# A change to a kernel

A Trainium2 kernel in raw Bass. Each change is traced through the code before it is run; then its result is given, and at the end why.

## The inputs

From the reference program:

~~~python
kernel_name = 'mk_flamingo_gated_d2_seqx_r4_d26c5f'
~~~

The reference program's inputs, by name, type and shape:

~~~text
x: float32 [1, 2048, 256]
ctx_1024: float32 [1, 1601, 256]
mask_BxS2_bk0: bool [1, 1601]
g_xattn: float32 [2]
g_ffn: float32 [2]
L0_xattn_g1: float32 [256]
L0_xattn_b1: float32 [256]
L0_xattn_g2: float32 [256]
L0_xattn_b2: float32 [256]
L0_xattn_Wq: float32 [256, 1024]
L0_xattn_Wkv: float32 [256, 2048]
L0_xattn_Wout: float32 [1024, 256]
L0_ffn_router_w: float32 [256, 8]
L0_ffn_router_b: float32 [8]
L0_ffn_W1: float32 [8, 256, 128]
L0_ffn_b1: float32 [8, 128]
L0_ffn_W2: float32 [8, 128, 256]
L0_ffn_b2: float32 [8, 256]
L1_xattn_Wq: float32 [256, 256]
L1_xattn_bq: float32 [256]
L1_xattn_Wk: float32 [256, 256]
L1_xattn_bk: float32 [256]
L1_xattn_Wv: float32 [256, 256]
L1_xattn_bv: float32 [256]
L1_xattn_Wo: float32 [256, 256]
L1_xattn_bo: float32 [256]
L1_ffn_w_gate: float32 [1024, 256]
L1_ffn_w_up: float32 [1024, 256]
L1_ffn_w_down: float32 [256, 1024]
~~~

## The kernel

This version passes the check below. Parts that the changes do not touch are left out, as marked.

~~~python
import concourse.bass as bass
from concourse import mybir
from contextlib import ExitStack
FP32 = mybir.dt.float32
FP16 = mybir.dt.float16
BF16 = mybir.dt.bfloat16
ALU = mybir.AluOpType
ACT = mybir.ActivationFunctionType
AX = mybir.AxisListType
P = 128
D = 256
DC = D // P
TOK = 2048
NX = TOK // P
CTX = 1601
NCT = -(-CTX // P)
CTXP = NCT * P
CTX_LAST = CTX - (NCT - 1) * P
QB = 512
NU = TOK // QB
HALF = P // 2
# ... lines 22 to 29 left out
FF = 1024
ROUND = 1.5 * 2.0 ** 23
def wait(eng, sem, value):
    if not isinstance(value, int) or value > 0:
        eng.wait_ge(sem, value)
# ... lines 35 to 50 left out
def allocate(nc, ctx):
    m = Memory()
    def sb(name, shape, dt=FP32):
        return ctx.enter_context(nc.sbuf_tensor(name, shape, dt))
# ... lines 55 to 60 left out
    m.tg = sb("tanh_gates", [P, 4])
    m.slot = [ctx.enter_context(nc.psum_tensor(f"slot{n}", [P, 1024], FP32)) for n in range(2)]
    m.bank = [ctx.enter_context(nc.psum_tensor(f"bank{n}", [P, 512], FP32)) for n in range(2)]
    m.wide = ctx.enter_context(nc.psum_tensor("wide", [P, 1024], FP32))
    return m
def stage_setup(nc, m, x_in, gates_in):
    with Semaphores(nc, "setup") as sem, ExitStack() as ctx:
# ... lines 68 to 71 left out
        block = ctx.enter_context(nc.Block())
        @block.sync
        def _(sp):
            sp.dma_start(gates[:, :], gates_in[0:1, :].broadcast_to([P, 4])).then_inc(gates_sem, 16)
            sp.dma_start(m.x[:, :, :], x_in.rearrange("(t p) d -> p t d", p=P)).then_inc(x_in_sem, 16)
            sp.wait_ge(x_in_sem, 16)
        @block.gpsimd
        def _(pool):
            nc.gpsimd.memset(m.ident[:, :], 0.0).then_inc(zeroed, 1)
            pool.wait_ge(zeroed, 1)
            nc.gpsimd.affine_select(out=m.ident[:, :], in_=m.ident[:, :], compare_op=ALU.not_equal, fill=1.0,
                                    base=0, pattern=[[-1, P]], channel_multiplier=1)
        @block.scalar
        def _(act):
            act.wait_ge(gates_sem, 16)
            nc.scalar.activation(m.tg[:, :], gates[:, :], ACT.Tanh)
def stage_norm(nc, m, tag, src, nt, hi=None, lo=None, norms=1, affine=None, load=None, rows=None):
    groups = [list(range(a, min(a + 4, nt))) for a in range(0, nt, 4)] if rows is None else []
    with Semaphores(nc, tag) as sem, ExitStack() as ctx:
        def sb(name, shape, dt=FP32):
            return ctx.enter_context(nc.sbuf_tensor(f"{tag}_{name}", shape, dt))
        stats = sb("stats", [P, nt, 6])
# ... lines 94 to 105 stand in the diff
        n_load = 0
        if load is not None:
            n_load = 1 + (CTX_LAST < P)
        @block.sync
        def _(sp):
            if load is not None:
                full = (nt - 1) * P
                sp.dma_start(src[:, 0:nt - 1, :], load[0:full, :].rearrange("(t p) d -> p t d", p=P)).then_inc(loaded, 16)
                sp.wait_ge(padded, 1)
                sp.dma_start(src[0:CTX_LAST, nt - 1, :], load[full:full + CTX_LAST, :]).then_inc(loaded, 16)
            if affine is not None:
                sp.dma_start(gb[:, :, :], affine).then_inc(gb_loaded, 16)
        @block.vector
        def _(dve):
            nc.vector.memset(eps[:, :], EPS).then_inc(eps_set, 1)
# ... lines 121 to 142 stand in the diff
                    n = g * DC + c
                    dve.wait_ge(hi_done, n + 1)
                    nc.vector.tensor_tensor(lo[:, c, g * 512:g * 512 + w], y[:, n % 2, 0:w],
                                            hi[:, c, g * 512:g * 512 + w], ALU.subtract).then_inc(lo_done, 1)
# ... lines 147 to 155 stand in the diff
                w = len(tiles) * P
                for c in range(DC):
                    n = g * DC + c
                    act.wait_ge(turned, n + 1)
                    if n >= 2:
                        act.wait_ge(lo_done, n - 1)
                    if affine is None:
                        nc.scalar.activation(y[:, n % 2, 0:w], m.slot[n % 2][:, 0:w], ACT.Copy).then_inc(y_ready, 1)
                    else:
                        nc.scalar.activation(y[:, n % 2, 0:w], m.slot[n % 2][:, 0:w], ACT.Identity,
                                             bias=gb[:, 1, c:c + 1], scale=gb[:, 0, c:c + 1]).then_inc(y_ready, 1)
                    act.wait_ge(y_ready, n + 1)
                    nc.scalar.activation(hi[:, c, g * 512:g * 512 + w], y[:, n % 2, 0:w], ACT.Copy).then_inc(hi_done, 1)
# ... lines 169 to 175 stand in the diff
                        pe.wait_ge(y_ready, n - 1)
                    for j, t in enumerate(tiles):
                        last = nc.tensor.transpose(m.slot[n % 2][:, j * P:(j + 1) * P], xn[:, t, c * P:(c + 1) * P],
                                                   m.ident[:, :])
                    last.then_inc(turned, 1)
class Attention:
    def __init__(self, name, latents, head, heads, q_scale, biased, gate):
# ... lines 183 to 188 left out
        self.stacked = head < HALF
        self.q_scale = q_scale
        self.biased = biased
        self.gate = gate
        self.ring = 8 if self.stacked else 5
        self.nl = NX if latents else 0
        self.nt = self.nl + NCT
# ... lines 196 to 205 left out
        self.kparts = [(j * self.nt // n, (j + 1) * self.nt // n) for j in range(n)]
        self.pool_tiles = [t for t in range(self.nt) if t * 20 // 29 != (t + 1) * 20 // 29] if not self.stacked else []
        self.dve_tiles = [t for t in range(self.nt) if t not in self.pool_tiles] if not self.stacked else []
        if self.stacked:
            self.raw_at, self.den_after, self.att_at, self.out_after = 3, 4, 10, 14
# ... lines 211 to 217 stand in the diff
    MS = a.msteps
    G, PITCH, QW, NB, RP = a.heads, a.pitch, a.qblock, a.nblock, a.ring
    PAIRS = G // 2
# ... lines 221 to 223 left out
    with Semaphores(nc, a.name) as sem, ExitStack() as ctx:
        def sb(name, shape, dt=FP32):
            return ctx.enter_context(nc.sbuf_tensor(f"{a.name}_{name}", shape, dt))
# ... lines 227 to 239 left out
        qdiag = sb("q_diag", [P, TOK // QW, G, QW], FP16)
# ... lines 241 to 243 left out
        k_op = [[sb(f"k_op{h}{n}", [P, KEYS], FP16) for n in range(n_pass)] for h in range(G)]
        q_op = [[sb(f"q_op{h}{n}", [P, TOK], FP16) for n in range(n_pass)] for h in range(G)]
# ... lines 246 to 252 left out
        rden = sb("rden", [P, QB])
        att = sb("att", [P, QB])
        gated = sb("gated", [P, 2 * QB])
# ... lines 256 to 258 left out
        mbias = sb("mask_bias", [P, NT])
        if a.biased:
            qk_bias, bscale = sb("qk_bias", [P, 2]), sb("bias_scale", [P, 2])
            bv = sb("bv", [P, a.groups, P])
            bo = sb("bo", [P, D])
# ... lines 264 to 271 stand in the diff
        k_laid = [sem(f"k_laid{c}") for c in range(len(a.kparts))]
        q_laid = [sem(f"q_laid{u}") for u in range(NU)]
# ... lines 274 to 278 left out
        gated_ready, res_added = sem("gated_ready"), sem("res_added")
# ... lines 280 to 282 left out
        block = ctx.enter_context(nc.Block())
# ... lines 284 to 311 left out
        def y_before(it):
            return groups_before(it) if a.biased else it * NKQ
        @block.sync
        def _(sp):
# ... lines 316 to 321 stand in the diff
            sp.wait_ge(zeros_set, 1)
            def lay_q(u, i):
                wait(sp, scores_ready, i * STEPS + (u + 1) * NS if i is not None else 0)
                c = slice(u * QB, (u + 1) * QB)
                for h in range(G):
# ... lines 327 to 334 left out
                    for dst, src in parts:
                        sp.dma_start(dst, src).then_inc(q_laid[u], 16)
            def lay_shift(i, u):
                sp.wait_ge(shift_ready, i * NU + u + 1)
                for h in range(G):
                    dst = q_op[h][-1][HALF:HALF + 1, u * QB:(u + 1) * QB].rearrange("o (j q) -> o j q", q=QW)
                    sp.dma_start(dst, shift[:, h * QW:(h + 1) * QW]).then_inc(shift_laid, 16)
            def lay_k(n, i):
                lo, hi = a.kparts[n]
                wait(sp, scores_ready, i * STEPS + (NU - 1) * NS + hi * PAIRS if i is not None else 0)
                c = slice(lo * P, hi * P)
                for h in range(G):
# ... lines 347 to 354 left out
                    for dst, src in parts:
                        sp.dma_start(dst, src).then_inc(k_laid[n], 16)
            def group(i, last=False):
                if not last:
                    sp.wait_ge(w_split, i + 2)
                    sp.wait_ge(zeros_set, 1)
                    sp.dma_start(w_st[:, :], w_in[i + 2, :, :]).then_inc(w_loaded, 16)
                lay_shift(i, 1)
                sp.wait_ge(out_ready, place(i, 0))
                sp.wait_ge(zeros_set, 1)
                sp.dma_start(wo[:, :], wo_in[i, :, :]).then_inc(wo_loaded, 16)
# ... lines 366 to 379 left out
            sp.wait_ge(w_split, 1)
            sp.dma_start(w_st[:, :], w_in[1, :, :]).then_inc(w_loaded, 16)
# ... lines 382 to 385 left out
                lay_q(u, None)
            lay_shift(0, 0)
# ... lines 388 to 393 stand in the diff
                scale = wscale[:, 0:1].broadcast_to([P, 3 * DC * P])
                pool.wait_ge(w_loaded, n * 16 + 16)
                nc.gpsimd.tensor_tensor(w_hi[:, :], w_st[:, 0:3 * DC * P], scale, ALU.mult)
                if a.biased:
                    nc.gpsimd.tensor_tensor(qk_bias[:, :], w_st[:, 3 * DC * P:], bscale[:, :], ALU.mult)
                nc.gpsimd.tensor_tensor(w16[:, :], w_st[:, 0:3 * DC * P], scale, ALU.mult).then_inc(split16, 1)
                pool.wait_ge(split16, n + 1)
                nc.gpsimd.tensor_tensor(w_lo[:, :], w16[:, :], w_hi[:, :], ALU.subtract).then_inc(w_split, 1)
            def divide(i, u):
                pool.wait_ge(raw_ready, place(i, u))
                pool.wait_ge(inverted, place(i, u))
                nc.gpsimd.tensor_tensor(att[:, :], att[:, :], rden[:, :], ALU.mult).then_inc(att_ready, 1)
            def residual(i, u):
                pool.wait_ge(gated_ready, place(i, u))
                pool.wait_ge(res_added, place(i, u))
                o = (u - 1) % NU
                xs = m.x[:, 4 * o:4 * o + 4, :].rearrange("p t d -> p (t d)")
                nc.gpsimd.tensor_tensor(xs, gated[:, :], xs, ALU.add).then_inc(res_added, 1)
            def add(i, u, t):
# ... lines 413 to 423 left out
                nc.gpsimd.tensor_tensor(acc_p[:, u % 2, :], before, prob[:, k % RP, :], ALU.add).then_inc(added_p, 1)
            def group(i, last=False):
                for u in range(NU):
                    for t in range(NS):
# ... lines 428 to 434 left out
                        if t in a.pool_tiles:
                            add(i, u, t)
            nc.gpsimd.memset(wscale[:, :], WSCALE)
            if a.biased:
                nc.gpsimd.memset(bscale[:, 1:2], 1.0)
                nc.gpsimd.memset(bscale[:, 0:1], a.q_scale)
# ... lines 441 to 448 stand in the diff
            divide(a.groups, 0)
            residual(a.groups, 0)
        @block.scalar
        def _(act):
            def project_values(it):
                g0, y0 = groups_before(it), y_before(it)
                for n, tiles in enumerate(a.vgroups):
                    w = len(tiles) * P
                    act.wait_ge(proj_done, g0 + n + 1)
                    src = bank_of(n)[:, 0:w]
                    if a.biased:
                        act.wait_ge(y_used, y0 + n - RY + 1)
                        nc.scalar.activation(y[:, n % RY, 0:w], src, ACT.Copy, scale=1.0 / WSCALE).then_inc(proj_read, 1)
                    else:
                        dst = val[:, tiles[0]:tiles[-1] + 1, :].rearrange("p t c -> p (t c)")
                        nc.scalar.activation(dst, src, ACT.Copy, scale=1.0 / WSCALE).then_inc(proj_read, 1)
            def project_next(it, n0):
                g0, y0, yn = groups_before(it), y_before(it), n0 if a.biased else 0
                for j in range(NKQ):
                    n, b = n0 + j, (yn + j) % RY
                    w = a.kchunks[j][1] if j < NK else QB
                    act.wait_ge(proj_done, g0 + n + 1)
                    wait(act, y_used, y0 + yn + j - RY + 1)
                    src = bank_of(n)[:, 0:w]
                    scale = (1.0 if j < NK else a.q_scale) / WSCALE
                    if a.biased:
                        bias = qk_bias[:, 1:2] if j < NK else qk_bias[:, 0:1]
                        nc.scalar.activation(y[:, b, 0:w], src, ACT.Identity, bias=bias, scale=scale).then_inc(proj_read, 1)
                    else:
                        nc.scalar.activation(y[:, b, 0:w], src, ACT.Copy, scale=scale).then_inc(proj_read, 1)
            def take_raw(i, u):
                act.wait_ge(av_done, (i * NU + u) * NT + 1)
                nc.scalar.activation(att[:, :], m.bank[(u - 1) % 2][:, :], ACT.Copy).then_inc(raw_ready, 1)
            def gate_outputs(i, u, slot):
                act.wait_ge(out_ready, place(i, u))
                nc.scalar.activation(gated[:, :], m.slot[slot][:, :], ACT.Copy, scale=m.tg[:, a.gate:a.gate + 1]).then_inc(gated_ready, 1)
            def group(i, last=False):
# ... lines 486 to 489 left out
                for u in range(NU):
                    if u == NEXT_AT and not last:
                        project_next(i + 1, NV)
                    for t in range(NS):
# ... lines 494 to 499 left out
                        if k >= RP:
                            o = (k - RP) // PAIRS
                            act.wait_ge(av_done, i * TILES + o + 2)
                            for tiles, added in ((a.pool_tiles, added_p), (a.dve_tiles, added_v)):
                                if o % NT in tiles:
                                    act.wait_ge(added, summed(tiles, i, o // NT, max(tiles.index(o % NT), 1)))
# ... lines 506 to 513 stand in the diff
            take_raw(a.groups, 0)
            gate_outputs(a.groups, 0, 0)
        @block.vector
        def _(dve):
            chain = [0]
            link_sem = sem("dve_chain")
            def link(ins):
# ... lines 521 to 528 stand in the diff
                nc.vector.memset(ones[:, :], 1.0)
                nc.vector.memset(acc_v[:, 1, :], 1.0)
                nc.vector.memset(acc_p[:, 1, :], 1.0)
# ... lines 532 to 544 stand in the diff
            if a.biased:
                dve.wait_ge(bias_loaded, 32)
# ... lines 547 to 560 stand in the diff
                    w = len(tiles)
                    dve.wait_ge(proj_read, g0 + n + 1)
                    row = bv[:, group:group + 1, :] if isinstance(group, int) else bv[:, bass.ds(group, 1), :]
                    nc.vector.tensor_tensor(val[:, tiles[0]:tiles[-1] + 1, :],
                                            y[:, n % RY, 0:w * P].rearrange("p (t c) -> p t c", c=P),
                                            row.broadcast_to([P, w, P]), ALU.add).then_inc(y_used, 1)
            def project_next(it, n0):
                g0, yn = groups_before(it), n0 if a.biased else 0
                for c in range(len(a.kparts)):
                    wait(dve, k_laid[c], it * 16 * 3 * G)
                for j in range(NKQ):
                    key = j < NK
                    if not key:
                        wait(dve, q_laid[j - NK], it * 16 * 3 * G)
                    c0, w = a.kchunks[j][:2] if key else ((j - NK) * QB, QB)
                    hi, lo = (kn_hi, kn_lo) if key else (qn_hi, qn_lo)
# ... lines 577 to 580 left out
                    nc.vector.tensor_tensor(lo[:, c0:c0 + w], own, hi[:, c0:c0 + w], ALU.subtract).then_inc(y_used, 1)
                    if key and not a.kchunks[j][2]:
                        b0 = c0 - NL * P
                        km = kmask[:, b0:b0 + w]
                        nc.vector.scalar_tensor_tensor(km, hi[:, c0:c0 + w], k0[:, 0:1], valid[:, b0:b0 + w],
                                                       ALU.subtract, ALU.mult).then_inc(kmask_part, 1)
# ... lines 587 to 595 left out
            def max_step(unit, s):
                c, j = s // NB, s % NB
                w = a.mchunks[c][1]
                if s == 0:
                    wait(dve, neg_ready, unit)
                dve.wait_ge(max_ready, unit * MS + s + 1)
                nc.vector.reduce_max(part_max[:, j:j + 1, c], wide[s % 2][:, 0:w], AX.X).then_inc(max_used, 1)
# ... lines 603 to 609 left out
            def add(i, u, t):
# ... lines 611 to 621 left out
                nc.vector.tensor_tensor(acc_v[:, u % 2, :], before, prob[:, k % RP, :], ALU.add).then_inc(added_v, 1)
# ... lines 623 to 629 left out
            def group(i, last=False):
                project_values(i + 1, i)
                for u in range(NU):
# ... lines 633 to 636 left out
                    for t in range(NS):
# ... lines 638 to 644 left out
                        if not a.stacked:
                            if t:
                                add(i, u, t - 1)
                            elif u:
                                add(i, u - 1, NT - 1)
                    if finding:
                        max_of_unit(ahead(i, u))
# ... lines 652 to 657 stand in the diff
                    max_step(u, s)
                max_of_unit(u)
# ... lines 660 to 667 left out
        def _(pe):
            def project_values(it):
                g0 = groups_before(it)
                pe.wait_ge(w_split, it + 1)
                for n, tiles in enumerate(a.vgroups):
                    wait(pe, proj_read, g0 + n - 3 if n >= 4 else 0)
                    for z, t in enumerate(tiles):
                        src = (m.xh, m.xl) if t < NL else (m.ch, m.cl)
# ... lines 676 to 681 left out
            def project_next(it, n0):
                g0 = groups_before(it)
                wait(pe, w_split, 1 if n0 == 0 else 0)
                for j in range(NKQ):
                    n, key = n0 + j, j < NK
                    c0, w, tokens = a.kchunks[j] if key else ((j - NK) * QB, QB, True)
                    src = (m.xh, m.xl) if tokens else (m.ch, m.cl)
                    c1 = c0 if tokens else c0 - NL * P
                    wait(pe, proj_read, g0 + n - 3 if n >= 4 else 0)
                    for q, (wt, half) in enumerate([(w_hi, 0), (w_hi, 1), (w_lo, 0)]):
                        for c in range(DC):
                            ins = nc.tensor.matmul(bank_of(n)[:, 0:w], weights(wt, 1 if key else 0, c), src[half][:, c, c1:c1 + w],
                                                   start=(q == 0 and c == 0), stop=(q == 2 and c == DC - 1))
                    ins.then_inc(proj_done, 1)
            max_before = [None, None]
            def max_step(unit, s, u):
# ... lines 698 to 700 left out
                src = (kmask if masked else kn_hi)[:, first:first + w]
# ... lines 702 to 768 left out
            def group(i, last=False):
# ... lines 770 to 772 left out
                for u in range(NU):
# ... lines 774 to 780 left out
                    for t in range(NS):
# ... lines 782 to 799 left out
                            outputs(i, u, k % 2)
                            k += 1
# ... lines 802 to 809 stand in the diff
                if u:
                    turn(u)
# ... lines 812 to 818 left out
def stage_experts(nc, m, gate, rw_in, rb_in, w1_in, b1_in, w2_in, b2_in):
    NB = TOK // QB
    STEPS = NB * NE
    with Semaphores(nc, "moe") as sem, ExitStack() as ctx:
        def sb(name, shape, dt=FP32):
            return ctx.enter_context(nc.sbuf_tensor(f"moe_{name}", shape, dt))
# ... lines 825 to 840 left out
        routed, exp_done, dvec = sem("routed"), sem("exp_done"), sem("dve_chain")
# ... lines 842 to 847 left out
        block = ctx.enter_context(nc.Block())
# ... lines 849 to 855 left out
        def _(sp):
            sp.wait_ge(zeroed, 1)
            sp.dma_start(rw[:, :, :], rw_in.rearrange("(c p) e -> p c e", p=P)).then_inc(loaded, 16)
            sp.dma_start(b2[0:NE, :], b2_in).then_inc(loaded, 16)
            sp.dma_start(b1[:, :], b1_in).then_inc(loaded, 16)
            sp.dma_start(rb[:, :], rb_in[0:1, :].broadcast_to([P, NE])).then_inc(loaded, 16)
            for c in range(DC):
                sp.dma_start(w1[:, c, :, :], w1_in[:, c * P:(c + 1) * P, :].rearrange("e p f -> p e f")).then_inc(loaded, 16)
            sp.dma_start(w2[:, :, :], w2_in.rearrange("e f d -> f e d")).then_inc(loaded, 16)
        @block.gpsimd
        def _(pool):
            for n, (w, hi, lo, _) in enumerate(splits):
                pool.wait_ge(w_hi_done, 2 * n + 2)
                nc.gpsimd.tensor_tensor(flat(lo), flat(w), flat(hi), ALU.subtract).then_inc(w_ready, 1)
        @block.scalar
        def _(act):
            act.wait_ge(loaded, 16 * 7)
            for n, (w, hi, lo, s) in enumerate(splits):
                nc.scalar.activation(flat(w), flat(w), ACT.Copy, scale=s).then_inc(w_hi_done, 1)
                act.wait_ge(w_hi_done, 2 * n + 1)
                nc.scalar.activation(flat(hi), flat(w), ACT.Copy).then_inc(w_hi_done, 1)
            act.wait_ge(shifted, 1)
            nc.scalar.activation(flat(lg), flat(lg), ACT.Exp).then_inc(exp_done, 1)
            for g in range(NB):
                act.wait_ge(wt_turned, g + 1)
                nc.scalar.activation(wt_h[:, g * QB:(g + 1) * QB], sbank(g), ACT.Copy).then_inc(wt_read, 1)
            for n in range(STEPS):
                e = n % NE
                act.wait_ge(h_ready, n + 1)
                if n >= 2:
                    act.wait_ge(y_done, n - 1)
                nc.scalar.activation(h[:, n % 2, :], hbank(n), ACT.Gelu, bias=b1[:, e:e + 1], scale=1.0 / WSCALE).then_inc(h_done, 1)
                act.wait_ge(y_done, n + 1)
                if n >= 2:
                    act.wait_ge(step_used, n - 1)
                nc.scalar.activation(y_h[:, n % 2, :], y[:, n % 2, :], ACT.Copy).then_inc(yh_done, 1)
        @block.vector
        def _(dve):
            chain = [0]
            def link(ins):
                chain[0] += 1
                ins.then_inc(dvec, 1)
                dve.wait_ge(dvec, chain[0])
# ... lines 899 to 931 left out
            def residual(b):
                dve.wait_ge(step_used, (b + 1) * NE)
                for z in range(2):
                    xs = m.x[:, 4 * b + 2 * z:4 * b + 2 * z + 2, :].rearrange("p t d -> p (t d)")
                    ins = nc.vector.scalar_tensor_tensor(xs, obank(b, z), tgs[:, 0:1], xs, ALU.mult, ALU.add)
# ... lines 937 to 948 left out
        def _(pe):
# ... lines 950 to 1006 left out
            for n in range(STEPS):
                if n + 1 < STEPS:
                    if n >= 1:
# ... lines 1010 to 1043 stand in the diff
            def link(ins):
                chain[0] += 1
# ... lines 1046 to 1052 stand in the diff
            for t in range(NX):
                ins = nc.vector.tensor_reduce(amax[:, t:t + 1], xn[:, t, :], AX.X, ALU.max, apply_absolute_value=True)
            link(ins)
            link(nc.vector.tensor_scalar(amax[:, :], amax[:, :], 1e-5, None, ALU.max))
            link(nc.vector.reciprocal(ascale[:, :], amax[:, :]))
            nc.vector.tensor_scalar(ascale[:, :], ascale[:, :], 127.0, None, ALU.mult)
            link(nc.vector.tensor_scalar(adq[:, :], amax[:, :], 1.0 / 127.0, None, ALU.mult))
            dve.wait_ge(wmean_done, 1)
# ... lines 1061 to 1103 stand in the diff
                act.wait_ge(down_ready, t - 1)
            nc.scalar.activation(ht[:, t % 2, :, :].rearrange("p k q -> p (k q)"), m.wide[:, :], ACT.Copy).then_inc(ht_ready, 1)
        @block.scalar
        def _(act):
            act.wait_ge(scales_ready, 1)
            for t in range(NX):
                act.wait_ge(gate_ready, t + 1)
                if t >= 2:
                    act.wait_ge(h_done, t - 1)
                nc.scalar.activation(sg[:, t % 2, :], m.slot[0][:, :], ACT.Silu, scale=gs[:, t:t + 1]).then_inc(silu_done, 1)
                if t:
                    take_h(t - 1, act)
            take_h(NX - 1, act)
        @block.tensor
        def _(pe):
            pe.wait_ge(wsum_done, 1)
            nc.tensor.matmul(m.bank[0][:, 0:3], ones[:, :], wsum[:, :], start=True, stop=True).then_inc(wmean_done, 1)
            def turn_x(t):
                pe.wait_ge(xi_ready, t + 1)
                pe.wait_ge(scales_ready, 1) if t == 0 else pe.wait_ge(xt_ready, t)
                for c in range(DC):
                    ins = nc.tensor.transpose(m.bank[0][:, c * P:(c + 1) * P], xi[:, t % 2, c * P:(c + 1) * P], m.ident[:, :])
                ins.then_inc(xt_turned, 1)
            def gate_up(t):
                pe.wait_ge(xt_ready, t + 1)
                for n, (slot, used, ready) in enumerate(((m.slot[0], silu_done, gate_ready), (m.slot[1], h_done, up_ready))):
                    if t == 0:
                        pe.wait_ge(wq_done, n + 1)
                    else:
# ... lines 1133 to 1139 stand in the diff
                pe.wait_ge(hi_ready, t + 1)
                if t:
                    pe.wait_ge(ht_ready, t)
                for k in range(KF):
                    ins = nc.tensor.transpose(m.wide[:, k * P:(k + 1) * P], hh[:, t % 2, k * P:(k + 1) * P], m.ident[:, :])
                ins.then_inc(h_turned, 1)
            def down(t):
                pe.wait_ge(ht_ready, t + 1)
                if t == 0:
                    pe.wait_ge(wq_done, 3)
                else:
                    pe.wait_ge(x_done, t)
                for k in range(KF):
# ... lines 1153 to 1163 stand in the diff
    with Semaphores(nc, "context") as sem, ExitStack() as ctx:
        c32 = ctx.enter_context(nc.sbuf_tensor("ctx_t", [P, DC, CTXP], FP32))
# ... lines 1166 to 1168 left out
        block = ctx.enter_context(nc.Block())
        @block.sync
        def _(sp):
            sp.dma_start(c32[:, :, 0:CTX], ctxt_in.rearrange("(c p) t -> p c t", p=P)).then_inc(loaded, 16)
        @block.gpsimd
        def _(pool):
            nc.gpsimd.memset(c32[:, :, CTX:CTXP], 0.0).then_inc(padded, 1)
        @block.vector
        def _(dve):
            dve.wait_ge(loaded, 16)
            dve.wait_ge(padded, 1)
            for c in range(DC):
                nc.vector.tensor_copy(m.ch[:, c, :], c32[:, c, :]).then_inc(hi_done, 1)
            for c in range(DC):
                dve.wait_ge(hi_done, c + 1)
                nc.vector.tensor_tensor(m.cl[:, c, :], c32[:, c, :], m.ch[:, c, :], ALU.subtract)
def stage_store(nc, m, out):
    with Semaphores(nc, "store") as sem, ExitStack() as ctx:
        stored = sem("stored")
        block = ctx.enter_context(nc.Block())
        @block.sync
        def _(sp):
            sp.dma_start(out.rearrange("(t p) d -> p t d", p=P), m.x[:, :, :]).then_inc(stored, 16)
            sp.wait_ge(stored, 16)
def flamingo_kernel(nc, t, out, stages=4):
    with ExitStack() as ctx:
        m = allocate(nc, ctx)
        stage_setup(nc, m, t["x"], t["gates"])
        if stages >= 1:
            with nc.sbuf_tensor("ctx_rows", [P, NCT, D], FP32) as rows:
                stage_norm(nc, m, "nc0", rows, NCT, m.ch, m.cl, affine=t["gb1"], load=t["ctx"])
            stage_norm(nc, m, "nx0", m.x, NX, m.xh, m.xl, norms=2, affine=t["gb2"])
            stage_attention(nc, m, Attention("a0", True, 64, 2, 0.125, False, 0), t["w0"], t["wo0"], (t["mask_row"], t["mask_cols"]))
        if stages >= 2:
            stage_norm(nc, m, "nx1", m.x, NX, m.xh, m.xl)
            stage_experts(nc, m, 2, t["rw"], t["rb"], t["w1"], t["eb1"], t["w2"], t["eb2"])
# ... lines 1205 to 1216 stand in the diff
            L1_xattn_Wq, L1_xattn_bq, L1_xattn_Wk, L1_xattn_bk, L1_xattn_Wv, L1_xattn_bv, L1_xattn_Wo, L1_xattn_bo,
            L1_ffn_w_gate, L1_ffn_w_up, L1_ffn_w_down):
# ... lines 1219 to 1272 left out
~~~

## The check

Each version is built for the chip and then run in the instruction-level simulator with its race detector on. The run must end, and the outputs must be finite and agree with the reference within bounds. A version can fail by a data race, a semaphore race, a deadlock, NaN or inf, wrong values, a read of memory that it has not written, or a refusal by the build. The simulator fills memory that was never written with NaN and refuses most reads of bytes that still belong to an earlier tile. The race detector takes semaphore waits and drains, with what follows from them, as order. Queue order serves between TensorE's matmuls and transposes, except in the row-tile case below; on another engine it does not order a compute instruction's write after an earlier compute instruction's read, whatever the distance. It also counts as data races, when nothing orders them, two engines on one PSUM bank and 32-partition quadrant, reads included; two matmuls from different row tiles of one tiling mode into one bank and quadrant; and two Pool instructions in which different Q7 cores both read or both write the same 16 partitions, the cores being counted from each operand's start partition. A wait on an engine's compute instruction covers its earlier compute instructions. Most reads of SBUF or PSUM bytes last written under another tensor's name are refused, padding included.

## Change 1, to the kernel above

~~~diff
--- before.py
+++ after.py
@@ -94,12 +94,14 @@
         mv = sb("mv", [P, nt, 2])
         std = sb("std", [P, nt])
         rstd = sb("rstd", [P, nt])
+        var2 = sb("var2", [P, nt])
         eps = sb("eps", [P, 1])
         xn = sb("xn", [P, nt, D]) if rows is None else rows
         y = sb("y", [P, 2, 512])
         gb = sb("gb", [P, 2, DC])
         loaded, gb_loaded = sem("loaded"), sem("gb_loaded")
         padded, eps_set, stats_done = sem("padded"), sem("eps_set"), sem("stats_done")
+        var2_done = sem("var2_done")
         aggregated, std_done, rstd_done, normed = sem("aggregated"), sem("std_done"), sem("rstd_done"), sem("normed")
         turned, y_ready, hi_done, lo_done = sem("turned"), sem("y_ready"), sem("hi_done"), sem("lo_done")
         block = ctx.enter_context(nc.Block())
@@ -121,22 +123,27 @@
             if load is not None:
                 nc.vector.memset(src[:, nt - 1, :], 0.0).then_inc(padded, 1)
                 dve.wait_ge(loaded, 16 * n_load)
-            for r in range(norms):
-                a = src if r == 0 else xn
-                if r:
-                    dve.wait_ge(normed, nt * r)
-                for t in range(nt):
-                    nc.vector.bn_stats(stats[:, t, :], a[:, t, :]).then_inc(stats_done, 1)
-                for t in range(nt):
-                    dve.wait_ge(stats_done, r * nt + t + 1)
-                    nc.vector.bn_aggr(mv[:, t, :], stats[:, t, :]).then_inc(aggregated, 1)
-                dve.wait_ge(std_done, r + 1)
-                nc.vector.reciprocal(rstd[:, :], std[:, :]).then_inc(rstd_done, 1)
-                dve.wait_ge(rstd_done, r + 1)
-                dve.wait_ge(aggregated, (r + 1) * nt)
-                for t in range(nt):
-                    nc.vector.tensor_scalar(xn[:, t, :], a[:, t, :], mv[:, t, 0:1], rstd[:, t:t + 1],
-                                            ALU.subtract, ALU.mult).then_inc(normed, 1)
+            for t in range(nt):
+                nc.vector.bn_stats(stats[:, t, :], src[:, t, :]).then_inc(stats_done, 1)
+            for t in range(nt):
+                dve.wait_ge(stats_done, t + 1)
+                nc.vector.bn_aggr(mv[:, t, :], stats[:, t, :]).then_inc(aggregated, 1)
+            dve.wait_ge(std_done, 1)
+            nc.vector.reciprocal(rstd[:, :], std[:, :]).then_inc(rstd_done, 1)
+            dve.wait_ge(rstd_done, 1)
+            dve.wait_ge(aggregated, nt)
+            if norms == 2:
+                nc.vector.tensor_tensor(var2[:, :], mv[:, :, 1], rstd[:, :], ALU.mult).then_inc(rstd_done, 1)
+                dve.wait_ge(rstd_done, 2)
+                nc.vector.tensor_tensor(var2[:, :], var2[:, :], rstd[:, :], ALU.mult).then_inc(var2_done, 1)
+                dve.wait_ge(std_done, 2)
+                nc.vector.reciprocal(var2[:, :], std[:, :]).then_inc(rstd_done, 1)
+                dve.wait_ge(rstd_done, 3)
+                nc.vector.tensor_tensor(rstd[:, :], rstd[:, :], var2[:, :], ALU.mult).then_inc(rstd_done, 1)
+                dve.wait_ge(rstd_done, 4)
+            for t in range(nt):
+                nc.vector.tensor_scalar(xn[:, t, :], src[:, t, :], mv[:, t, 0:1], rstd[:, t:t + 1],
+                                        ALU.subtract, ALU.mult).then_inc(normed, 1)
             for g, tiles in enumerate(groups):
                 w = len(tiles) * P
                 for c in range(DC):
@@ -147,9 +154,11 @@
         @block.scalar
         def _(act):
             act.wait_ge(eps_set, 1)
-            for r in range(norms):
-                act.wait_ge(aggregated, (r + 1) * nt)
-                nc.scalar.activation(std[:, :], mv[:, :, 1], ACT.Sqrt, bias=eps[:, 0:1]).then_inc(std_done, 1)
+            act.wait_ge(aggregated, nt)
+            nc.scalar.activation(std[:, :], mv[:, :, 1], ACT.Sqrt, bias=eps[:, 0:1]).then_inc(std_done, 1)
+            if norms == 2:
+                act.wait_ge(var2_done, 1)
+                nc.scalar.activation(std[:, :], var2[:, :], ACT.Sqrt, bias=eps[:, 0:1]).then_inc(std_done, 1)
             if affine is not None:
                 act.wait_ge(gb_loaded, 16)
             for g, tiles in enumerate(groups):
@@ -169,7 +178,7 @@
         @block.tensor
         def _(pe):
             for g, tiles in enumerate(groups):
-                pe.wait_ge(normed, (norms - 1) * nt + tiles[-1] + 1)
+                pe.wait_ge(normed, tiles[-1] + 1)
                 for c in range(DC):
                     n = g * DC + c
                     if n >= 2:
@@ -211,7 +220,7 @@
         else:
             self.raw_at, self.den_after, self.att_at, self.out_after = 2, 4, 10, 13
         self.turn_after, self.res_at = 7, self.out_after + 2
-def stage_attention(nc, m, a, w_in, wo_in, mask_in, bv_in=None, bo_in=None):
+def stage_attention(nc, m, a, w_in, wo_in, mask_in, bv_in=None, bo_in=None, ahead_of_use=()):
     NT, NL, KEYS = a.nt, a.nl, a.keys
     NK, NV = len(a.kchunks), len(a.vgroups)
     NKQ = NK + NU
@@ -264,8 +273,9 @@
             bos = sb("bo_gated", [P, D])
         w_loaded, w_split, wo_loaded = sem("w_loaded"), sem("w_split"), sem("wo_loaded")
         split16, wscale_set = sem("w_scaled"), sem("wscale_set")
+        fetched = sem("fetched")
         mask_loaded, bias_loaded = sem("mask_loaded"), sem("bias_loaded")
-        zeros_set, prep = sem("zeros_set"), sem("prep")
+        zeros_set, diag_zeroed, prep = sem("zeros_set"), sem("diag_zeroed"), sem("prep")
         proj_done, proj_read = sem("proj_done"), sem("proj_read")
         y_used, hi_ready = sem("y_used"), sem("hi_ready")
         next_ready, kmask_part = sem("next_ready"), sem("kmask_part")
@@ -316,6 +326,8 @@
             sp.dma_start(w_st[:, :], w_in[0, :, :]).then_inc(w_loaded, 16)
             sp.dma_start(valid_u8[:, :], mask_in[0][0:1, :].broadcast_to([P, CTXP])).then_inc(mask_loaded, 16)
             sp.dma_start(mcol_u8[:, :], mask_in[1]).then_inc(mask_loaded, 16)
+            for dst, src in ahead_of_use:
+                sp.dma_start(dst, src).then_inc(fetched, 16)
             if a.biased:
                 sp.dma_start(bv[:, :, :].rearrange("p n c -> p (n c)"), bv_in[0:1, :].broadcast_to([P, a.groups * P])).then_inc(bias_loaded, 16)
                 sp.dma_start(bo[:, :], bo_in[0:1, :].broadcast_to([P, D])).then_inc(bias_loaded, 16)
@@ -388,6 +400,7 @@
             with sp.Fori(0, a.groups - 1) as i:
                 group(i)
             group(a.groups - 1, last=True)
+            wait(sp, fetched, 16 * len(ahead_of_use))
         @block.gpsimd
         def _(pool):
             def split(n):
@@ -441,8 +454,21 @@
             nc.gpsimd.memset(w16[:, 0:1], 0.0).then_inc(wscale_set, 1)
             pool.wait_ge(wscale_set, 1)
             split(0)
+            nc.gpsimd.memset(qdiag[:, :, :, :], 0.0).then_inc(diag_zeroed, 1)
+            pool.wait_ge(diag_zeroed, 1)
+            for h in range(G):
+                lo = 0 if a.stacked else HALF
+                nc.gpsimd.memset(k_op[h][-1][lo:P, :], 1.0)
+                ins = nc.gpsimd.memset(q_op[h][-1][lo:P, :], 0.0)
+            ins.then_inc(zeros_set, 1)
+            pool.wait_ge(zeros_set, 1)
             pool.wait_ge(proj_read, NKQ)
             split(1)
+            pool.wait_ge(prep, 1)
+            if a.biased:
+                for t in range(NX):
+                    nc.gpsimd.tensor_tensor(m.x[:, t, :], m.x[:, t, :], bos[:, :], ALU.add)
+            nc.gpsimd.memset(gated[:, 0:1], 0.0).then_inc(res_added, 1)
             with pool.Fori(0, a.groups - 1) as i:
                 group(i)
             group(a.groups - 1, last=True)
@@ -506,8 +532,9 @@
                         slot = slots.index(("scores", u, t))
                         nc.scalar.activation(prob[:, k % RP, :], m.slot[slot % 2][:, :], ACT.Exp,
                                              bias=mbias[:, t // PAIRS:t // PAIRS + 1]).then_inc(probs_ready, 1)
+            act.wait_ge(w_split, 1)
+            project_next(0, 0)
             act.wait_ge(prep, 1)
-            project_next(0, 0)
             with act.Fori(0, a.groups - 1) as i:
                 group(i)
             group(a.groups - 1, last=True)
@@ -521,8 +548,7 @@
                 chain[0] += 1
                 ins.then_inc(link_sem, 1)
                 dve.wait_ge(link_sem, chain[0])
-            nc.vector.memset(mbias[:, :], 0.0)
-            nc.vector.memset(qdiag[:, :, :, :], 0.0)
+            link(nc.vector.memset(mbias[:, :], 0.0))
             nc.vector.memset(wo[:, :], 0.0)
             nc.vector.memset(m.bank[1][:, :], 1.0)
             if not a.stacked:
@@ -532,13 +558,6 @@
             if a.stacked:
                 row = m.ident[:, :].rearrange("p (g c) -> p g c", c=PITCH)[:, :, PITCH // 2:PITCH // 2 + 1]
                 nc.vector.tensor_copy(spread[:, :].rearrange("p (g c) -> p g c", c=PITCH), row.broadcast_to([P, G, PITCH]))
-            for h in range(G):
-                for op, v in ((k_op, 1.0), (q_op, 0.0)):
-                    t = op[h][-1]
-                    lo = 0 if a.stacked else HALF
-                    link(nc.vector.memset(t[lo:P, :], 0.0))
-                    link(nc.vector.memset(t[HALF:HALF + 1, :], v))
-            nc.vector.memset(rden[:, :], 0.0).then_inc(zeros_set, 1)
             dve.wait_ge(mask_loaded, 32)
             nc.vector.tensor_copy(valid[:, :], valid_u8[:, :])
             link(nc.vector.tensor_scalar(mbias[:, NL:NT], mcol_u8[:, :], -1.0, -MASKED, ALU.add, ALU.mult))
@@ -547,14 +566,10 @@
                 ones_cols = bv[:, :, :].rearrange("p n (h c) -> p (n h) c", c=PITCH)[:, :, PITCH // 2:]
                 link(nc.vector.memset(ones_cols, 1.0))
                 link(nc.vector.tensor_scalar(bos[:, :], bo[:, :], m.tg[:, a.gate:a.gate + 1], None, ALU.mult))
-                for t in range(NX):
-                    ins = nc.vector.tensor_tensor(m.x[:, t, :], m.x[:, t, :], bos[:, :], ALU.add)
-                link(ins)
             nc.vector.memset(rden[:, 0:1], 0.0).then_inc(prep, 1)
             nc.vector.memset(rden[:, 1:2], 0.0).then_inc(av_done, 1)
             nc.vector.memset(rden[:, 2:3], 0.0).then_inc(added_p, 1)
             nc.vector.memset(rden[:, 3:4], 0.0).then_inc(added_v, 1)
-            nc.vector.memset(rden[:, 4:5], 0.0).then_inc(res_added, 1)
             def project_values(it, group):
                 g0 = groups_before(it)
                 for n, tiles in enumerate(a.vgroups if a.biased else []):
@@ -652,6 +667,7 @@
                 if not a.stacked:
                     add(i, NU - 1, NT - 1)
             k0 = kn_hi[:, NL * P:NL * P + 1]
+            dve.wait_ge(diag_zeroed, 1)
             project_next(0, 0)
             for u in range(AHEAD):
                 for s in range(MS):
@@ -802,8 +818,8 @@
                         if t == a.turn_after and (not last or u < AHEAD + 1):
                             turn(ahead(i, u))
                 values(i, NU - 1, NT - 1, groups)
+            project_next(0, 0)
             pe.wait_ge(prep, 1)
-            project_next(0, 0)
             pe.wait_ge(next_ready, 1)
             for u in range(AHEAD):
                 max_before[:] = [None, None]
@@ -1010,34 +1026,30 @@
                         first(n + 1)
                     spread(n + 1)
                 second(n)
-def stage_quantised(nc, m, xn, gate, wg_in, wu_in, wd_in):
+def stage_quantised(nc, m, xn, gate, wf):
     KF = FF // P
     with Semaphores(nc, "ffn") as sem, ExitStack() as ctx:
         def sb(name, shape, dt=FP32):
             return ctx.enter_context(nc.sbuf_tensor(f"ffn_{name}", shape, dt))
-        wf = [sb(f"w{n}", [P, 2048]) for n in range(3)]
         wq = [sb(f"wq{n}", [P, 2048], BF16) for n in range(3)]
         ones = sb("ones", [P, P])
         wsum, wmean, wscale = sb("wsum", [P, 3]), sb("wmean", [P, 3]), sb("wscale", [P, 3])
         amax, ascale, adq = sb("amax", [P, NX]), sb("ascale", [P, NX]), sb("adq", [P, NX])
+        gain = sb("gain", [P, 1])
         gs, us = sb("gate_scale", [P, NX]), sb("up_scale", [P, NX])
         xi = sb("xi", [P, 2, D])
-        xt = sb("xt", [P, 2, DC, P], BF16)
+        xt = sb("xt", [P, 3, DC, P], BF16)
         sg = sb("silu", [P, 2, FF])
         hh = sb("h", [P, 2, FF])
         hmax, hscale, hdq = sb("hmax", [P, 2]), sb("hscale", [P, 2]), sb("hdq", [P, 2])
         ht = sb("ht", [P, 2, KF, P], BF16)
-        w_loaded, dvec, wsum_done, wmean_done, wq_done = sem("w_loaded"), sem("dve_chain"), sem("wsum_done"), sem("wmean_done"), sem("wq_done")
+        dvec, wsum_done, wmean_done, wq_done = sem("dve_chain"), sem("wsum_done"), sem("wmean_done"), sem("wq_done")
+        xi_part = sem("xi_part")
         xi_ready, xt_turned, xt_ready = sem("xi_ready"), sem("xt_turned"), sem("xt_ready")
         gate_ready, up_ready, silu_done, h_done = sem("gate_ready"), sem("up_ready"), sem("silu_done"), sem("h_done")
         hi_ready, h_turned, ht_ready, down_ready, x_done = sem("hi_ready"), sem("h_turned"), sem("ht_ready"), sem("down_ready"), sem("x_done")
         scales_ready = sem("scales_ready")
         block = ctx.enter_context(nc.Block())
-        @block.sync
-        def _(sp):
-            for n, w in enumerate((wg_in, wu_in)):
-                sp.dma_start(wf[n][:, :].rearrange("p (c f) -> p c f", c=DC), w.rearrange("(c p) f -> p c f", p=P)).then_inc(w_loaded, 16)
-            sp.dma_start(wf[2][:, :].rearrange("p (k d) -> p k d", k=KF), wd_in.rearrange("(k p) d -> p k d", p=P)).then_inc(w_loaded, 16)
         @block.vector
         def _(dve):
             chain = [0]
@@ -1046,7 +1058,6 @@
                 ins.then_inc(dvec, 1)
                 dve.wait_ge(dvec, chain[0])
             nc.vector.memset(ones[:, :], 1.0)
-            dve.wait_ge(w_loaded, 48)
             for n in range(3):
                 ins = nc.vector.tensor_reduce(wsum[:, n:n + 1], wf[n][:, :], AX.X, ALU.add, apply_absolute_value=True)
             ins.then_inc(wsum_done, 1)
@@ -1061,43 +1072,47 @@
             link(nc.vector.tensor_scalar(wmean[:, :], m.bank[0][:, 0:3], 1.0 / (FF * D), 1e-5, ALU.mult, ALU.max))
             link(nc.vector.reciprocal(wscale[:, :], wmean[:, :]))
             nc.vector.tensor_scalar(gs[:, :], adq[:, :], wmean[:, 0:1], None, ALU.mult)
+            nc.vector.tensor_scalar(gain[:, :], wmean[:, 2:3], m.tg[:, gate:gate + 1], None, ALU.mult)
             nc.vector.tensor_scalar(us[:, :], adq[:, :], wmean[:, 1:2], None, ALU.mult).then_inc(scales_ready, 1)
             for n in range(3):
                 link(nc.vector.tensor_scalar(wf[n][:, :], wf[n][:, :], wscale[:, n:n + 1], ROUND, ALU.mult, ALU.add))
                 link(nc.vector.tensor_scalar(wf[n][:, :], wf[n][:, :], ROUND, 1.0, ALU.subtract, ALU.min))
                 nc.vector.tensor_scalar(wq[n][:, :], wf[n][:, :], -1.0, None, ALU.max).then_inc(wq_done, 1)
-            def quantise_x(t):
-                link(nc.vector.tensor_scalar(xi[:, t % 2, :], xn[:, t, :], ascale[:, t:t + 1], ROUND, ALU.mult, ALU.add))
-                nc.vector.tensor_scalar(xi[:, t % 2, :], xi[:, t % 2, :], ROUND, 127.0, ALU.subtract, ALU.min).then_inc(xi_ready, 1)
             def take_x(t):
                 dve.wait_ge(xt_turned, t + 1)
-                nc.vector.tensor_scalar(xt[:, t % 2, :, :].rearrange("p c q -> p (c q)"), m.bank[0][:, 0:D], -128.0, None, ALU.max).then_inc(xt_ready, 1)
+                nc.vector.tensor_scalar(xt[:, t % 3, :, :].rearrange("p c q -> p (c q)"), m.bank[0][:, 0:D], -128.0, None, ALU.max).then_inc(xt_ready, 1)
             def residual(t):
                 dve.wait_ge(down_ready, t + 1)
                 nc.vector.scalar_tensor_tensor(m.x[:, t, :], m.bank[1][:, 0:D], hdq[:, t % 2:t % 2 + 1], m.x[:, t, :], ALU.mult, ALU.add).then_inc(x_done, 1)
-            quantise_x(0)
             take_x(0)
+            take_x(1)
             for t in range(NX):
-                if t + 1 < NX:
-                    quantise_x(t + 1)
-                    take_x(t + 1)
                 dve.wait_ge(up_ready, t + 1)
                 dve.wait_ge(silu_done, t + 1)
                 nc.vector.scalar_tensor_tensor(hh[:, t % 2, :], m.slot[1][:, :], us[:, t:t + 1], sg[:, t % 2, :],
                                                ALU.mult, ALU.mult).then_inc(h_done, 1)
                 dve.wait_ge(h_done, t + 1)
+                mx = hmax[:, t % 2:t % 2 + 1]
+                link(nc.vector.tensor_reduce(mx, hh[:, t % 2, :], AX.X, ALU.max, apply_absolute_value=True))
                 if t:
                     residual(t - 1)
-                mx = hmax[:, t % 2:t % 2 + 1]
-                link(nc.vector.tensor_reduce(mx, hh[:, t % 2, :], AX.X, ALU.max, apply_absolute_value=True))
-                link(nc.vector.tensor_scalar(mx, mx, 1e-5, None, ALU.max))
+                link(nc.vector.tensor_scalar(mx, mx, 1e-5, 1.0 / 127.0, ALU.max, ALU.mult))
                 link(nc.vector.reciprocal(hscale[:, t % 2:t % 2 + 1], mx))
-                link(nc.vector.tensor_scalar(hscale[:, t % 2:t % 2 + 1], hscale[:, t % 2:t % 2 + 1], 127.0, None, ALU.mult))
-                link(nc.vector.tensor_scalar(hdq[:, t % 2:t % 2 + 1], mx, 1.0 / 127.0, wmean[:, 2:3], ALU.mult, ALU.mult))
-                link(nc.vector.tensor_scalar(hdq[:, t % 2:t % 2 + 1], hdq[:, t % 2:t % 2 + 1], m.tg[:, gate:gate + 1], None, ALU.mult))
                 link(nc.vector.tensor_scalar(hh[:, t % 2, :], hh[:, t % 2, :], hscale[:, t % 2:t % 2 + 1], ROUND, ALU.mult, ALU.add))
                 nc.vector.tensor_scalar(hh[:, t % 2, :], hh[:, t % 2, :], ROUND, 127.0, ALU.subtract, ALU.min).then_inc(hi_ready, 1)
+                link(nc.vector.tensor_scalar(hdq[:, t % 2:t % 2 + 1], mx, gain[:, :], None, ALU.mult))
+                if t + 2 < NX:
+                    take_x(t + 2)
             residual(NX - 1)
+        @block.gpsimd
+        def _(pool):
+            pool.wait_ge(scales_ready, 1)
+            for t in range(NX):
+                if t >= 2:
+                    pool.wait_ge(xt_turned, t - 1)
+                nc.gpsimd.tensor_scalar(xi[:, t % 2, :], xn[:, t, :], ascale[:, t:t + 1], ROUND, ALU.mult, ALU.add).then_inc(xi_part, 1)
+                pool.wait_ge(xi_part, t + 1)
+                nc.gpsimd.tensor_scalar(xi[:, t % 2, :], xi[:, t % 2, :], ROUND, 127.0, ALU.subtract, ALU.min).then_inc(xi_ready, 1)
         def take_h(t, act):
             act.wait_ge(h_turned, t + 1)
             if t >= 2:
@@ -1133,7 +1148,7 @@
                         pe.wait_ge(used, t)
                     for z in range(2):
                         for c in range(DC):
-                            ins = nc.tensor.matmul(slot[:, z * 512:(z + 1) * 512], xt[:, t % 2, c, :],
+                            ins = nc.tensor.matmul(slot[:, z * 512:(z + 1) * 512], xt[:, t % 3, c, :],
                                                    wq[n][:, c * FF + z * 512:c * FF + (z + 1) * 512], start=(c == 0), stop=(c == DC - 1))
                     ins.then_inc(ready, 1)
             def turn_h(t):
@@ -1153,11 +1168,13 @@
                     ins = nc.tensor.matmul(m.bank[1][:, 0:D], ht[:, t % 2, k, :], wq[2][:, k * D:(k + 1) * D], start=(k == 0), stop=(k == KF - 1))
                 ins.then_inc(down_ready, 1)
             turn_x(0)
+            turn_x(1)
             gate_up(0)
             for t in range(NX):
                 if t + 1 < NX:
-                    turn_x(t + 1)
                     gate_up(t + 1)
+                if t + 2 < NX:
+                    turn_x(t + 2)
                 turn_h(t)
                 down(t)
 def stage_context(nc, m, ctxt_in):
@@ -1205,12 +1222,16 @@
         if stages >= 3:
             stage_norm(nc, m, "nx2", m.x, NX, m.xh, m.xl)
             stage_context(nc, m, t["ctxt"])
+            wf = [ctx.enter_context(nc.sbuf_tensor(f"ffn_w{n}", [P, FF * DC], FP32)) for n in range(3)]
+            chunks = (DC, DC, FF // P)
+            fetch = [(w[:, :].rearrange("p (c f) -> p c f", c=c), src.rearrange("(c p) f -> p c f", p=P))
+                     for w, c, src in zip(wf, chunks, (t["wg"], t["wu"], t["wd"]))]
             stage_attention(nc, m, Attention("a1", False, 16, 4, 0.25, True, 1), t["w1a"], t["wo1"], (t["all_row"], t["all_cols"]),
-                            t["bv"], t["bo"])
+                            t["bv"], t["bo"], fetch)
         if stages >= 4:
             with nc.sbuf_tensor("xn_rows", [P, NX, D], FP32) as rows:
                 stage_norm(nc, m, "nx3", m.x, NX, rows=rows)
-                stage_quantised(nc, m, rows, 3, t["wg"], t["wu"], t["wd"])
+                stage_quantised(nc, m, rows, 3, wf)
         stage_store(nc, m, out)
 def lay_out(x, ctx_1024, mask_BxS2_bk0, g_xattn, g_ffn, L0_xattn_g1, L0_xattn_b1, L0_xattn_g2, L0_xattn_b2, L0_xattn_Wq,
             L0_xattn_Wkv, L0_xattn_Wout, L0_ffn_router_w, L0_ffn_router_b, L0_ffn_W1, L0_ffn_b1, L0_ffn_W2, L0_ffn_b2,
~~~

### Trace

**Step 1. Hunks in order.**
- `stage_norm`: adds `var2`, `var2_done`. The two-pass loop becomes one pass with a second scale when `norms == 2`. The PE wait becomes `tiles[-1] + 1`.
- `stage_attention` signature: `ahead_of_use`. New semaphores `fetched`, `diag_zeroed`.
- SP: extra loads into `ahead_of_use`, and a final wait on `fetched`.
- Pool: takes over zeroing `qdiag`, filling `k_op` (now all 1.0) and `q_op`, `zeros_set`, the `m.x += bos` adds, and the `res_added` seed through `gated[:, 0:1]`.
- ACT and PE: `project_next(0, 0)` moves ahead of the `prep` wait.
- DVE: those memsets go, with the full `rden` memset; `mbias` is linked; a `diag_zeroed` wait is added.
- `stage_quantised`: weights come in as `wf`; adds `gain`, a 3-deep `xt`, Pool quantising `xi`, reordered DVE and PE loops.
- `flamingo_kernel`: allocates `wf` outside and builds `fetch`.

**Step 2. Norm, `norms == 2`, on values.** The mean of the first result is 0 and its variance is `var * rstd * rstd`. The code forms exactly that in `var2`, takes Sqrt with eps, inverts it and multiplies into `rstd`. The final `(x - mean) * rstd` matches two passes.

**Step 3. Norm, on order.** `rstd_done` counts 1, 2, 3, 4 on DVE, each waited for before the dependent read. ACT rewrites `std` after `var2_done` 1, which follows the first reciprocal's read of `std`. DVE rewrites `var2` after `std_done` 2, which follows ACT's read. `mv[:, :, 1]` is read after `aggregated` reaches nt. With norms=1, rstd is the old one. `normed` ends at nt, so `tiles[-1] + 1` is reachable: 4 for the first group, 16 for the last at NX.

**Step 4. Do ones in every spare `k_op` row change the scores?** Formerly only row HALF was 1. The spare `q_op` rows are memset to 0.0 and only row HALF is filled, by `lay_shift`. A spare product is 1 × 0 = 0. `16 * 3 * G` gives three pieces per head for both q and k; their row positions are left out, but a pairing of pieces is needed for the scores anyway. Values stand.

**Step 5. Pool cores.** For the unstacked head the memsets start at partition 64, so core 0 serves 64–79, while `qdiag` gave those to core 4. The Trainium skill (GPSIMD engine reference) says consecutive Pool instructions are no barrier between cores. `pool.wait_ge(diag_zeroed, 1)` stands before, and `pool.wait_ge(zeros_set, 1)` after. The `k_op` and `q_op` memsets share one start. No unordered pair remains.

**Step 6. What else did `zeros_set` order?** It used to cover DVE's `memset(wo)`. SP loads `wo` after `sp.wait_ge(out_ready, place(i, 0))`. That output is issued by PE after `pe.wait_ge(prep, 1)`, and `prep` is a DVE instruction after the memset. Ordered by another route. SP's `lay_q` and `lay_k` still follow `zeros_set`, now from Pool's last fill, which covers its earlier ones.

**Step 7. DVE links removed.** Does `mbias` get rewritten unordered? It is now `link(nc.vector.memset(mbias...))`. For `wo`, `ones`, `acc_v`, `spread` and `valid`, the later `link(nc.vector.tensor_scalar(mbias[:, NL:NT]...` waits on an instruction behind all of them. `rden` full memset gone: the first `divide(0, 0)` waits `inverted`; the writer of `rden` is left out, and the seeds 1.0 in `m.bank[1]` and `acc` point to a dummy reciprocal pass over the full tile. Its complete coverage is not visible.

**Step 8. PE before `prep`.** Can projection hit `m.bank[1]` while DVE memsets it? `bank_of` is left out. Group i's values are projected by `project_values`, first in DVE's `group`, and `take_raw(i, u)` at u=0 reads `m.bank[1]`, `bank[(u - 1) % 2]`, in that group's step loop; the projections cycle four banks, by `g0 + n - 3 if n >= 4`, with 13 or more key tiles. Placing `bank[1]` among them would risk that unread sum, so the printed lines point to the slots. DVE touches no slot before `prep`. PE has `w_split` ≥ 1 inside `project_next`.

**Step 9. ACT before `prep`.** It reads `qk_bias`, written by Pool in `split(0)` before `w_split`; the new `act.wait_ge(w_split, 1)` covers that. `split(1)` rewrites it after `proj_read` NKQ. `mbias` is read only after `prep`.

**Step 10. Deadlock at startup.** Pool posts `diag_zeroed` and `zeros_set` before waiting `proj_read`. DVE needs the masks, biases and `diag_zeroed`, then serves `y_used`. ACT and PE then reach NKQ. SP issues `w_in[1]` after `w_split` 1, so `split(1)` gets its weights. Pool's `prep` comes from DVE before `project_next`. No cycle.

**Step 11. Pool's x adds and `gated`.** `bos` is linked before `prep`, which Pool awaits. The adds precede the `gated[:, 0:1]` memset, whose `res_added` is waited for in `residual`. ACT writes `gated` after `out_ready`; that output uses `att`, whose `divide` is a later Pool instruction than the memset, so the memset comes first provided the left-out PE output code awaits `att_ready`, as reading `att` requires. All `res_added` increments are now on one engine.

**Step 12. Prefetch.** The two chunk shapes are 2 × 1024 and 8 × 256, each 2048 columns. Three loads make 48, and SP waits 48 at the end; for a0 the helper skips 0. `wf` outlives both stages under one name, so its reads see those bytes. It adds 24 KiB during a1; the total cannot be formed. The removed `w_loaded` wait has no remaining waiter.

**Step 13. Quantised, first trips.** Pool waits `scales_ready`, a DVE instruction behind `ascale`. It writes xi[0] and xi[1] with `xi_part` between its two operations. PE `turn_x(0)` writes bank 0 after `scales_ready`, hence after the `wmean` read; `turn_x(1)` waits `xt_ready` 1. DVE takes both. At t=0 PE runs `gate_up(1)` after `h_done` 1, then `turn_x(2)`; DVE posts `hi_ready` 1 and then waits `xt_turned` 3. PE does not need `hi_ready` before `turn_x(2)`. No cycle.

**Step 14. Middle and last trips.** At t=5 `take_x(7)` writes xt[1], last read by `gate_up(4)`; DVE has `up_ready` 6. Pool's xi for t=7 waits `xt_turned` 6, the transpose of tile 5, same slot. `residual(4)` reads hdq[0] and waits `down_ready` 5; PE reaches `down(4)` before `gate_up(6)`, and ACT's `take_h(4)` needs only `silu_done` order. `hh` slot reuse at t follows `residual(t-2)` in trip t−1. At t=13 tile 15 is turned and taken; at 14 and 15 both sides skip.

**Step 15. Quantised values.** `mx` becomes max/127, its reciprocal is 127/max, and `hdq` = mx × `gain`, `gain` being wmean × tanh gate. Same product as before. `gain` is unlinked at its write, but later links precede its read. hdq[t%2] is rewritten after links behind `residual(t-1)`. Pool's `tensor_scalar` takes SBUF operands and a [P, 1] fp32 scalar.

**Step 16. Weighing.** No fault was followed to a failure. What remains uncertain is left out: full writing of `rden`, `bank_of`, and a1's space. The riskiest new access is Pool's memset of `gated[:, 0:1]` against ACT's write; the `divide` instruction behind it, through `att_ready` and `out_ready`, closes it. The forecast is a pass.

Verdict before the run: it passes the check (chance of passing: 83 in 100).

### Result

The version passed the check.

## Why change 1 passed

A near version failed with a data race:

~~~text
RaceCondition: Serialization hazard (Pool instruction with Q7 core 4 writing SBUF partitions 64-79 then Pool instruction with Q7 core 0 writing SBUF partitions 64-79): the earlier instruction is Pool instruction #14 and engine Pool is only synchronized with Pool instructions through #12 when the current instruction issues; two Q7 cores both reading, or both writing, the same 16 SBUF partitions at the same time can corrupt data and hang the Pool engine (seen on trn2 hardware). Make the Pool engine wait for the earlier instruction's completion before it issues the current one.
Earlier instruction:
[cut]
~~~

From that version to this one:

~~~diff
--- before.py
+++ after.py
@@ -456,4 +456,5 @@
             split(0)
             nc.gpsimd.memset(qdiag[:, :, :, :], 0.0).then_inc(diag_zeroed, 1)
+            pool.wait_ge(diag_zeroed, 1)
             for h in range(G):
                 lo = 0 if a.stacked else HALF
@@ -461,4 +462,5 @@
                 ins = nc.gpsimd.memset(q_op[h][-1][lo:P, :], 0.0)
             ins.then_inc(zeros_set, 1)
+            pool.wait_ge(zeros_set, 1)
             pool.wait_ge(proj_read, NKQ)
             split(1)
~~~

The easiest place to break was the fill moved to Pool in `stage_attention`. `Attention("a0", True, 64, 2, ...)` has head 64, and `head < HALF` is 64 < 64, so `stacked` is false and `lo` is `HALF`, 64. The memset of `qdiag[:, :, :, :]` starts at partition 0, which gives partitions 64-79 to Q7 core 4. The next instruction, `nc.gpsimd.memset(k_op[h][-1][lo:P, :], 1.0)`, starts at 64, which gives them to core 0.

In this version `pool.wait_ge(diag_zeroed, 1)` stands between the two. The near version lacks it, and its message reports that order: core 4 writing 64-79, then core 0, with Pool synchronized only through #12. The earlier instruction, #14, is likely the `qdiag` memset; the message is cut before it names the pair. The unsynchronized gap fits `w_lo` and `qdiag` following the `split16` wait.

The rule that two cores may not both write the same 16 partitions unordered comes from the check and the message, which reports it from trn2 hardware. The Trainium skill's GPSIMD page adds that consecutive Pool instructions are no barrier between cores. For a1, with head 16, `lo` is 0 and the starts agree.

The trace in hindsight. The forecast was right. Step 5 decided it: it gave 64–79 to core 4 for `qdiag` and core 0 for the fill, and named `pool.wait_ge(diag_zeroed, 1)`. Step 16 nevertheless ranked the `gated` memset as riskiest, though the near version failed at the fill.

Step 14 is false in "ACT's `take_h(4)` needs only `silu_done` order". `take_h` has `act.wait_ge(h_turned, t + 1)`, here 5, and from t = 2 `act.wait_ge(down_ready, t - 1)`, here 3. PE reaches both without `gate_up(6)`, so no cycle follows.

Steps 6, 7, 8 and 11 rested on left-out lines: `place`, the writer of `rden`, `bank_of` and the output code. The pass settles those doubts, and a1's space, for the simulator and build only.

To carry over. When memsets move to Pool, compare the start partitions of neighbouring operands: where they differ, as 0 and 64 do here, any 16 partitions that both instructions read, or both write, go to different Q7 cores and need a wait or an explicit drain between the instructions.
